# A change to a kernel

A Trainium2 kernel in raw Bass. Each change is traced through the code before it is run; then its result is given, and at the end why.

## The reference

~~~python
import numpy as np
import jax
import jax.numpy as jnp
def _softmax(x, axis=-1):
    return jax.nn.softmax(x, axis=axis)
def _gelu(x):
    return jax.nn.gelu(x, approximate=True)
def _silu(x):
    return jax.nn.silu(x)
def _sigmoid(x):
    return jax.nn.sigmoid(x)
def _layernorm(x, axis=-1, eps=1e-05):
    m = jnp.mean(x, axis=axis, keepdims=True)
    v = jnp.var(x, axis=axis, keepdims=True)
    return (x - m) / jnp.sqrt(v + eps)
def _scatter_add(tgt, idx, src, axis=0):
    return tgt.at[idx].add(src)
def _segment_sum(src, seg, n):
    return jax.ops.segment_sum(src, seg, n)
kernel_name = 'mk_cond_resid_d1_seqx_r2_b8e4bc'
def setup_inputs(seed: int=0):
    np.random.seed(seed)
    _w = jnp.asarray
    def _rec_inputs():
        import jax
        import jax.numpy as jnp
        _rk = jax.random.key(seed)
        x = 7.22e-05 + 1 * jax.random.normal(jax.random.fold_in(_rk, 1), (128, 128, 512), jnp.float32)
        _lenS = 128 - jax.random.randint(jax.random.fold_in(_rk, 7), (128,), 0, max(1, 128 // 4) + 1, jnp.int32)
        _lenS2 = 128 - jax.random.randint(jax.random.fold_in(_rk, 8), (128,), 0, max(1, 128 // 4) + 1, jnp.int32)
        cond_8 = jax.random.uniform(jax.random.fold_in(_rk, 11), (128, 8), jnp.float32, 0.0, 0.999837)
        return (x, cond_8)
    x, cond_8 = _rec_inputs()
    def _L0_cond_setup():
        import jax, jax.numpy as jnp
        import numpy as np
        key = jax.random.key(seed)
        k1, k2, k3, k4, k5 = jax.random.split(key, 5)
        B, N, T, O, G = (32, 128, 512, 512, 8)
        x = jax.random.normal(k1, (B, N, T), dtype=jnp.float32)
        y = jax.random.uniform(k2, (B, G), dtype=jnp.float32)
        weight = jax.random.normal(k3, (G, O, T), dtype=jnp.float32) * (1.0 / np.sqrt(T))
        mask = jax.random.uniform(k4, (O, T), dtype=jnp.float32)
        bias = jax.random.normal(k5, (O,), dtype=jnp.float32)
        return {'x': x, 'y': y, 'weight': weight, 'mask': mask, 'bias': bias}
    _L0_cond_all = _L0_cond_setup()
    _L0_cond_in = {k: v for k, v in _L0_cond_all.items() if k in ('weight', 'mask', 'bias')}
    del _L0_cond_all
    return {'x': x, 'cond_8': cond_8, 'L0_cond_weight': _L0_cond_in['weight'], 'L0_cond_mask': _L0_cond_in['mask'], 'L0_cond_bias': _L0_cond_in['bias']}
def reference(x, cond_8, L0_cond_weight, L0_cond_mask, L0_cond_bias):
    import jax
    import jax.numpy as jnp
    def _L0_cond_ref(x, y, weight, mask, bias):
        import jax, jax.numpy as jnp
        import numpy as np
        masked_w = weight * mask[None, :, :]
        w_bot = jnp.einsum('bg,got->bot', y, masked_w)
        return jnp.einsum('bnt,bot->bno', x, w_bot) + bias
    x = x + _L0_cond_ref(x, cond_8, L0_cond_weight, L0_cond_mask, L0_cond_bias)
    return x
_drawn_inputs = setup_inputs
def setup_inputs(seed=0):
    import zlib
    import numpy as np
    out = dict(_drawn_inputs(seed))
    spreads = {}
    factors = {}
    for name, (base, spread) in spreads.items():
        noise = np.random.default_rng([zlib.crc32(name.encode()), seed]).standard_normal(out[name].shape)
        drawn = base * np.exp(spread * noise) if base else spread * noise
        out[name] = jnp.asarray(drawn.astype(out[name].dtype))
    for name, factor in factors.items():
        out[name] = (out[name] * factor).astype(out[name].dtype)
    return out
~~~

## The kernel

This version passes the check below.

~~~python
import concourse.bass as bass
from concourse import mybir
from contextlib import ExitStack
P = 128
NB, NN, NT, NO, NG = 128, 128, 512, 512, 8
W = 32
SL = 256
SLICES = NO // SL
WINDOWS = NB // W
KT = NT // P
UNITS = WINDOWS * SLICES
GB = 2
GROUPS = W // GB
STEPS = UNITS * GROUPS
CO = 16
CS = SL // CO
BURSTS = UNITS * CS
TR = 32
TO = TR // NG
TILES = P // TR
BANK = 512
BANKS = 8
assert CS == GROUPS
XRING = 10
MASKN = 2
OUTB = 6
WARM = 7
HALF = CS // 2
EARLY = GROUPS // 2
SOON = 3
PIECES = [(0, _g, 0, HALF) for _g in range(EARLY)] + [(0, _g, HALF, CS) for _g in range(EARLY)]
PIECES += [(0, _g, 0, CS) for _g in range(EARLY, GROUPS)]
PIECES += [(_u, _g, 0, CS) for _u in range(1, UNITS) for _g in range(GROUPS)]
LAST = len(PIECES) - 1
DONE_WITH = {(_u, _g): _m for _m, (_u, _g, _, _) in enumerate(PIECES)}
def bursts_before(m):
    if m < EARLY:
        return {2: (8, 9), 4: (10, 11), 6: (12, 13), 7: (14, 15)}.get(m, ())
    n = m - EARLY
    if n == 0:
        return (CS,)
    return () if n % 2 else tuple(b for b in (n + CS - 1, n + CS) if b < BURSTS)
AHEAD = {1, 3, 5, 7, 8, 10, 12, 14}
OWN_X = 2 * EARLY + GROUPS - EARLY
X_LEAD = 4
TAKEN = [(_b, _j) for _b in range(HALF) for _j in range(TILES)]
for _m in range(LAST + 1):
    TAKEN += [(_b, _j) for _b in bursts_before(_m) for _j in range(TILES)] + [(_m, None)]
TAKEN.append((LAST + 1, None))
BANK_OF = {_key: _i for _i, _key in enumerate(TAKEN)}
def on_vector(b, j):
    return j == 3 or j == 1 and b not in BY_VECTOR[:3]
def parts_of(b):
    if b % CS < CS - 1 and b != HALF - 1:
        return tuple((j, 0, GROUPS) for j in range(TILES))
    return tuple((j, at, end) for at, end in ((0, SOON), (SOON, GROUPS)) for j in range(TILES))
BY_VECTOR = (0, 1, 3, 7)
BY_POOL = tuple(_c for _c in range(CS) if _c not in BY_VECTOR)
DONE, _count = {}, [0, 0]
for _b in range(BURSTS):
    for _j, _, _g in parts_of(_b):
        _count[on_vector(_b, _j)] += 1
        DONE[_b, _j, _g] = _count[on_vector(_b, _j)]
LAST_UNIT = (WINDOWS - 1) * GROUPS
LOAD_W_AT = {LAST_UNIT - GROUPS + 14 + _c: _c for _c in range(0, CS, 2)}
def cond_resid_kernel(nc: bass.Bass, x, xn, w, mask, bias, yblk, eye, out):
    fp32 = mybir.dt.float32
    bf16 = mybir.dt.bfloat16
    ALU = mybir.AluOpType
    ACT = mybir.ActivationFunctionType
    ctx = ExitStack()
    with ctx:
        def sb(name, shape, dt):
            return ctx.enter_context(nc.sbuf_tensor(name, shape, dt))
        def sem(name):
            return ctx.enter_context(nc.semaphore(name))
        wbot = sb("wbot", [P, CS * GROUPS * KT * GB * CO], fp32)
        sums = wbot[:, :].rearrange("p (i q k h o) -> p i q k h o", i=CS, q=GROUPS, k=KT, h=GB)
        wm = sb("wm", [P, CS, NT], fp32)
        xs = sb("xs", [P, XRING, GB, KT, NN], fp32)
        staged = sb("staged", [P, OUTB, BANK], fp32)
        mask_sb = sb("mask_sb", [P, MASKN, NT], fp32)
        bias_sb = sb("bias_sb", [P, NO], fp32)
        y_sb = sb("y_sb", [P, WINDOWS, W * TO], fp32)
        eye_sb = sb("eye_sb", [P, P // CO + 1, P], bf16)
        ones_sb = eye_sb[:, P // CO, :]
        first_mask = xs[:, 2:2 + CS // 2, :, :, :].rearrange("p a b k n -> p (a b) (k n)")
        zeros = staged[:, 0, :].bitcast(bf16)
        ps = [ctx.enter_context(nc.psum_tensor(f"ps{i}", [P, BANK], fp32)) for i in range(BANKS)]
        s_zeros = sem("s_zeros")
        s_y = sem("s_y")
        s_y_rest = sem("s_y_rest")
        s_blank = sem("s_blank")
        s_eye = sem("s_eye")
        s_bias = sem("s_bias")
        s_w = [sem(f"s_w{i}") for i in range(CS)]
        s_mask = [sem(f"s_mask{i}") for i in range(CS)]
        s_mul_v = sem("s_mul_v")
        s_mul_p = sem("s_mul_p")
        s_x = [sem(f"s_x{i}") for i in range(XRING)]
        s_xn = [sem(f"s_xn{i}") for i in range(OUTB)]
        s_xb = sem("s_xb")
        s_s1 = sem("s_s1")
        s_ev_v = sem("s_ev_v")
        s_ev_a = sem("s_ev_a")
        s_s2 = sem("s_s2")
        s_o = sem("s_o")
        s_out = [sem(f"s_out{i}") for i in range(OUTB)]
        block = ctx.enter_context(nc.Block())
        def tile_ready(eng, b, j):
            eng.wait_ge(s_s1, b * TILES + j + 1)
            if b >= CS:
                u, c = divmod(b, CS)
                eng.wait_ge(s_s2, DONE_WITH[u - 1, c] + 1)
        def tile_place(b, j, first, end):
            u, c = divmod(b, CS)
            o = slice(j * TO, (j + 1) * TO)
            if u % 2:
                return sums[:, first:end, c, :, :, o].rearrange("p g k h o -> p (k h) g o")
            return sums[:, c, first:end, :, :, o].rearrange("p g k h o -> p (k h) g o")
        def tile_sums(b, j, first, end):
            return ps[BANK_OF[b, j] % BANKS][:, :].rearrange("p (a g o) -> p a g o", g=GROUPS, o=TO)[:, :, first:end, :]
        def tile_evicted(eng, b, j, end):
            eng.wait_ge(s_ev_v if on_vector(b, j) else s_ev_a, DONE[b, j, end])
        def masked(eng, s, c):
            if s == 0 and c in BY_VECTOR:
                eng.wait_ge(s_mul_v, BY_VECTOR.index(c) + 1)
            else:
                eng.wait_ge(s_mul_p, len(BY_POOL) + c + 1 if s else BY_POOL.index(c) + 1)
        def multiply_mask(eng, s, c):
            lead = LEAD[c] if s == 0 else c - c % 2
            eng.wait_ge(s_w[lead], 16 * (s + 1))
            eng.wait_ge(s_mask[lead], 16 * (s + 1))
            by = first_mask[:, c, :] if s == 0 else mask_sb[:, c % MASKN, :]
            return eng.tensor_tensor(wm[:, c, :], wm[:, c, :], by, ALU.mult)
        def rows_of(array, m):
            u, g, c, end = PIECES[m]
            return array[u * GROUPS + g, :, c * CO * GB:end * CO * GB]
        def staged_of(m):
            u, g, c, end = PIECES[m]
            return staged[:, m % OUTB, 0:(end - c) * CO * GB]
        def stored(eng, m):
            eng.wait_ge(s_out[m % OUTB], 16 * (m // OUTB + 1))
        @block.sync
        def _(eng):
            def load_w(s, c, count):
                if s:
                    eng.wait_ge(s_s1, ((WINDOWS * s - 1) * CS + c + count) * TILES)
                eng.dma_start(wm[:, c:c + count, :], w[s, :, c:c + count, :]).then_inc(s_w[c], 16)
                if s:
                    if c >= MASKN:
                        masked(eng, s, c - 1)
                    eng.dma_start(mask_sb[:, 0:count, :], mask[s, :, c:c + count, :]).then_inc(s_mask[c], 16)
                elif c:
                    eng.dma_start(first_mask[:, c:c + count, :], mask[s, :, c:c + count, :]).then_inc(s_mask[c], 16)
            def load_x(n):
                if n >= XRING:
                    eng.wait_ge(s_s2, DONE_WITH[divmod(n - XRING, GROUPS)] + 1)
                elif n >= 2:
                    masked(eng, 0, n * 2 - 4)
                    masked(eng, 0, n * 2 - 3)
                u, g = divmod(n, GROUPS)
                eng.dma_start(xs[:, n % XRING, :, :, :], x[u % WINDOWS * GROUPS + g]).then_inc(s_x[n % XRING], 16)
            def load_xn(m):
                stored(eng, m - OUTB)
                eng.dma_start(staged_of(m), rows_of(xn, m)).then_inc(s_xn[m % OUTB], 16)
            for c in range(HALF):
                load_w(0, c, 1)
            load_x(0)
            load_x(1)
            load_w(0, 8, 2)
            load_x(2)
            load_x(3)
            load_w(0, 10, 2)
            load_x(4)
            load_x(5)
            load_w(0, 12, 2)
            load_x(6)
            load_w(0, 14, 2)
            for n in range(7, XRING):
                load_x(n)
            for n in range(XRING, STEPS):
                load_x(n)
                if n in LOAD_W_AT:
                    load_w(1, LOAD_W_AT[n], 2)
                m = DONE_WITH[divmod(n - XRING, GROUPS)] + X_LEAD
                if m >= OWN_X:
                    load_xn(m)
            for m in range(DONE_WITH[divmod(STEPS - 1 - XRING, GROUPS)] + X_LEAD + 1, LAST + 1):
                load_xn(m)
        @block.scalar
        def _(eng):
            def evict(b):
                for j, first, end in parts_of(b):
                    if not on_vector(b, j):
                        tile_ready(eng, b, j)
                        eng.activation(tile_place(b, j, first, end), tile_sums(b, j, first, end),
                                       ACT.Copy).then_inc(s_ev_a, 1)
            def store_out(m):
                eng.wait_ge(s_o, m + 1)
                eng.dma_start(rows_of(out, m), staged_of(m)).then_inc(s_out[m % OUTB], 16)
            def store_last():
                for h in range(GB):
                    eng.wait_ge(s_o, LAST + h + 1)
                    eng.dma_start(out[STEPS - 1, :, h * SL:(h + 1) * SL],
                                  staged[:, LAST % OUTB, h * SL:(h + 1) * SL]).then_inc(s_out[LAST % OUTB], 16)
            eng.dma_start(y_sb[:, 0, :], yblk[0]).then_inc(s_y, 16)
            eng.dma_start(first_mask[:, 0, :], mask[0, :, 0, :]).then_inc(s_mask[0], 16)
            eng.wait_ge(s_blank, 1)
            for j in range(TILES):
                eng.dma_start(eye_sb[j * TR:j * TR + TO, :, :].rearrange("p v t -> p (v t)").bitcast(fp32),
                              eye[j]).then_inc(s_eye, 16)
            for b in range(HALF):
                evict(b)
                if b == HALF - 3:
                    eng.dma_start(bias_sb[:, :], bass.AP(tensor=bias.tensor, offset=bias.offset,
                                                         ap=[[0, P], [1, NO]])).then_inc(s_bias, 16)
            kept = 0
            for m in range(LAST + 1):
                if m == 5:
                    eng.dma_start(y_sb[:, 1:WINDOWS, :],
                                  yblk[1:WINDOWS].rearrange("w p c -> p w c")).then_inc(s_y_rest, 16)
                for i, b in enumerate(bursts_before(m)):
                    evict(b)
                    if i == 0:
                        for t in range(kept, m):
                            store_out(t)
                        kept = m
                if m - kept >= 2:
                    for t in range(kept, m):
                        store_out(t)
                    kept = m
            for t in range(kept, LAST):
                store_out(t)
            store_last()
            for i in range(OUTB):
                count = len(range(i, LAST + 1, OUTB)) + (GB - 1 if i == LAST % OUTB else 0)
                eng.wait_ge(s_out[i], 16 * count)
        @block.gpsimd
        def _(eng):
            eng.memset(eye_sb[:, :, :].rearrange("p v t -> p (v t)").bitcast(fp32), 0.0).then_inc(s_blank, 1)
            for s in range(SLICES):
                for c in range(CS) if s else BY_POOL:
                    multiply_mask(eng, s, c).then_inc(s_mul_p, 1)
        @block.vector
        def _(eng):
            def evict(b):
                for j, first, end in parts_of(b):
                    if on_vector(b, j):
                        tile_ready(eng, b, j)
                        eng.tensor_copy(tile_place(b, j, first, end), tile_sums(b, j, first, end)).then_inc(s_ev_v, 1)
            def bias_of(m):
                u, g, c, end = PIECES[m]
                o = u // WINDOWS * SL + c * CO
                width = (end - c) * CO
                return bias_sb[:, o:o + width].unsqueeze(1).to_broadcast([P, GB, width])
            def by_batch(at):
                return at.rearrange("p (b o) -> p b o", b=GB)
            def add_bias_to_x(m):
                slot = m % OUTB
                eng.wait_ge(s_xn[slot], 16 * len(range(m, OWN_X - 1, -OUTB)))
                eng.tensor_tensor(by_batch(staged_of(m)), by_batch(staged_of(m)), bias_of(m), ALU.add).then_inc(s_xb, 1)
            def add_sums(m):
                if m == 0:
                    eng.wait_ge(s_bias, 16)
                if m >= OWN_X:
                    eng.wait_ge(s_xb, m - OWN_X + 1)
                elif m >= OUTB:
                    stored(eng, m - OUTB)
                if m < LAST:
                    eng.wait_ge(s_s2, m + 1)
                    at = by_batch(staged_of(m))
                    total = ps[BANK_OF[m, None] % BANKS][:, 0:staged_of(m).shape[1]]
                    eng.tensor_tensor(at, by_batch(total), at if m >= OWN_X else bias_of(m), ALU.add).then_inc(s_o, 1)
                    return
                for h in range(GB):
                    at = staged_of(m)[:, h * SL:(h + 1) * SL]
                    eng.wait_ge(s_s2, m + h + 1)
                    eng.tensor_tensor(at, ps[BANK_OF[m + h, None] % BANKS][:, 0:SL], at, ALU.add).then_inc(s_o, 1)
            eng.memset(staged[:, 0, :], 0.0).then_inc(s_zeros, 1)
            multiply_mask(eng, 0, 0).then_inc(s_mul_v, 1)
            for b in range(HALF):
                if b + 1 in BY_VECTOR:
                    multiply_mask(eng, 0, b + 1).then_inc(s_mul_v, 1)
                evict(b)
            for m in range(LAST + 1):
                for b in bursts_before(m):
                    evict(b)
                if OWN_X <= m + 2 <= LAST:
                    add_bias_to_x(m + 2)
                add_sums(m)
        @block.tensor
        def _(eng):
            def room(key):
                i = BANK_OF[key]
                if i >= BANKS:
                    b, j = TAKEN[i - BANKS]
                    if j is None:
                        eng.wait_ge(s_o, b + 1)
                    else:
                        tile_evicted(eng, b, j, GROUPS)
                return ps[i % BANKS]
            def burst(b):
                u, c = divmod(b, CS)
                s, win = divmod(u, WINDOWS)
                own = s * SL // P + c * CO // P
                rows = [slice(j * TR, (j + 1) * TR) for j in range(TILES)]
                bank = [ps[BANK_OF[b, j] % BANKS] for j in range(TILES)]
                ahead, behind = b in AHEAD, u == 0 and b not in AHEAD
                others = [k for k in range(KT) if k != own]
                def add_x():
                    if b == 0:
                        eng.wait_ge(s_eye, 16 * TILES)
                    for j in range(TILES):
                        if ahead:
                            room((b, j))
                        ins = eng.matmul(bank[j][:, own * P:(own + 1) * P], eye_sb[rows[j], c % (P // CO), :],
                                         ones_sb[rows[j], :], start=ahead, stop=behind)
                        if behind:
                            ins.then_inc(s_s1, 1)
                if b == 0:
                    eng.wait_ge(s_y, 16)
                if b == CS:
                    eng.wait_ge(s_y_rest, 16)
                if win == 0:
                    masked(eng, s, c)
                if ahead:
                    add_x()
                for k in [own] + others if ahead else others + [own]:
                    for j in range(TILES):
                        if not ahead and k == others[0]:
                            room((b, j))
                        ins = eng.matmul(bank[j][:, k * P:(k + 1) * P], wm[rows[j], c, k * P:(k + 1) * P],
                                         y_sb[rows[j], win, :], start=not (ahead and k == own),
                                         stop=not (behind and k == own))
                        if not behind and k == (others[-1] if ahead else own):
                            ins.then_inc(s_s1, 1)
                if behind:
                    add_x()
            def piece(m):
                u, g, c, end = PIECES[m]
                n = u * GROUPS + g
                width = (end - c) * CO
                eng.wait_ge(s_x[n % XRING], 16 * (n // XRING + 1))
                if g in (0, SOON):
                    for j in range(TILES):
                        tile_evicted(eng, u * CS + end - 1, j, GROUPS if g else SOON)
                bank = room((m, None))
                for h in range(GB):
                    if m == LAST and h:
                        bank = room((m + h, None))
                    at_h = 0 if m == LAST else h * width
                    for k in range(KT):
                        at = sums[:, g, c:end, k, h, :] if u % 2 else sums[:, c:end, g, k, h, :]
                        ins = eng.matmul(bank[:, at_h:at_h + width], xs[:, n % XRING, h, k, :], at,
                                         start=(k == 0), stop=(k == KT - 1))
                    if m == LAST or h == GB - 1:
                        ins.then_inc(s_s2, 1)
            eng.wait_ge(s_zeros, 1)
            for _ in range(WARM):
                eng.matmul(ps[BANKS - 1][:, :], zeros[:, 0:P], zeros[:, 0:BANK], start=True, stop=True)
            for b in range(HALF):
                burst(b)
            for m in range(LAST + 1):
                for b in bursts_before(m):
                    burst(b)
                piece(m)
LEAD = {_c: _c if _c < HALF else _c - _c % 2 for _c in range(CS)}
def kernel(x, cond_8, L0_cond_weight, L0_cond_mask, L0_cond_bias):
    import numpy as np
    import concourse.bacc as bacc
    from concourse.bass_utils import run_bass_kernel_spmd
    fp32 = mybir.dt.float32
    nc = bacc.Bacc("TRN2", target_bir_lowering=False, num_devices=1, dynamic_dma_scratch_size=64)
    y = np.asarray(cond_8).T
    a = {
        "x": np.asarray(x).reshape(NB // GB, GB, NN, KT, P).transpose(0, 4, 1, 3, 2),
        "xn": np.asarray(x).reshape(NB // GB, GB, NN, SLICES, SL).transpose(3, 0, 2, 1, 4).reshape(STEPS, NN, GB * SL),
        "w": np.asarray(L0_cond_weight).reshape(NG, SLICES, CS, CO, NT).transpose(1, 3, 0, 2, 4)
        .reshape(SLICES, P, CS, NT),
        "mask": np.broadcast_to(np.asarray(L0_cond_mask).reshape(SLICES, CS, CO, 1, NT).transpose(0, 2, 3, 1, 4),
                                (SLICES, CO, NG, CS, NT)).reshape(SLICES, P, CS, NT),
        "bias": np.asarray(L0_cond_bias),
    }
    blocks = np.zeros((WINDOWS, CO, NG, GB, GROUPS, TO), y.dtype)
    for o in range(CO):
        blocks[:, o, :, :, :, o % TO] = y.reshape(NG, WINDOWS, GROUPS, GB).transpose(1, 0, 3, 2)
    a["yblk"] = blocks.reshape(WINDOWS, P, W * TO)
    eye = np.zeros((TILES, TO, P // CO + 1, P), np.uint16)
    for j in range(TILES):
        for o in range(TO):
            eye[j, o, P // CO, o::TO] = 0x3F80
            for v in range(P // CO):
                eye[j, o, v, v * CO + j * TO + o] = 0x3F80
    a["eye"] = eye.reshape(TILES, TO, (P // CO + 1) * P).view(np.float32)
    arrays, aps = {}, {}
    for name, v in a.items():
        arrays[f"in_{name}"] = v = np.ascontiguousarray(v)
        aps[name] = nc.dram_tensor(f"in_{name}", v.shape, mybir.dt.from_np(v.dtype), kind="ExternalInput").ap()
    out = nc.dram_tensor("out", (STEPS, NN, GB * SL), fp32, kind="ExternalOutput").ap()
    cond_resid_kernel(nc, aps["x"], aps["xn"], aps["w"], aps["mask"], aps["bias"], aps["yblk"], aps["eye"], out)
    r = run_bass_kernel_spmd(nc, [arrays], core_ids=[0])
    got = r.results[0]["out"].reshape(SLICES, NB // GB, NN, GB, SL)
    full = np.ascontiguousarray(got.transpose(1, 3, 2, 0, 4)).reshape(NB, NN, NO)
    first = got[0, :EARLY].reshape(EARLY, NN, 2, GB, SL // 2).transpose(0, 3, 1, 2, 4)
    full[:EARLY * GB, :, :SL] = first.reshape(EARLY * GB, NN, SL)
    return full
~~~

## The check

Each version is built for the chip and then run in the instruction-level simulator with its race detector on. The run must end, and the outputs must be finite and agree with the reference within bounds. A version can fail by a data race, a semaphore race, a deadlock, NaN or inf, wrong values, a read of memory that it has not written, or a refusal by the build. The simulator fills memory that was never written with NaN and refuses most reads of bytes that still belong to an earlier tile.

## Change 1, to the kernel above

~~~diff
--- before.py
+++ after.py
@@ -27,42 +27,60 @@
 WARM = 7
 HALF = CS // 2
 EARLY = GROUPS // 2
-SOON = 3
 PIECES = [(0, _g, 0, HALF) for _g in range(EARLY)] + [(0, _g, HALF, CS) for _g in range(EARLY)]
 PIECES += [(0, _g, 0, CS) for _g in range(EARLY, GROUPS)]
 PIECES += [(_u, _g, 0, CS) for _u in range(1, UNITS) for _g in range(GROUPS)]
 LAST = len(PIECES) - 1
+ENDING = ((0, 0, SL), (1, 0, SL // 2), (1, SL // 2, SL))
 DONE_WITH = {(_u, _g): _m for _m, (_u, _g, _, _) in enumerate(PIECES)}
-def bursts_before(m):
-    if m < EARLY:
-        return {2: (8, 9), 4: (10, 11), 6: (12, 13), 7: (14, 15)}.get(m, ())
-    n = m - EARLY
-    if n == 0:
-        return (CS,)
-    return () if n % 2 else tuple(b for b in (n + CS - 1, n + CS) if b < BURSTS)
+PAIRS = (LAST + 1) // 2
+def bursts_in(p):
+    if p < EARLY // 2:
+        return {0: ((2, 8, 0, KT),),
+                1: ((0, 9, 0, 2), (1, 9, 2, KT), (2, 10, 0, KT)),
+                2: ((0, 11, 0, KT), (1, 12, 0, KT), (2, 13, 0, KT)),
+                3: ((0, 14, 0, KT), (2, 15, 0, KT))}[p]
+    b = 2 * p + 2 * CS - 26
+    if p == EARLY // 2 or b >= BURSTS:
+        return ()
+    if halved(p):
+        return ((1, b, 0, KT), (2, b + 1, 0, KT))
+    return ((0, b, 0, 2), (1, b, 2, KT), (2, b + 1, 0, KT))
+def halved(p):
+    u, g, _, _ = PIECES[2 * p]
+    return u > 0 and g == 0
+IN_PAIR = [bursts_in(_p) for _p in range(PAIRS)]
+PLAIN = 2 * (1 + max(_p for _p in range(PAIRS) if IN_PAIR[_p]))
+IN_PAIR_OF = {_b: _p for _p in range(PAIRS) for _, _b, _, _ in IN_PAIR[_p]}
+SOON = 2
+def bursts_of(p):
+    return sorted({b for _, b, _, _ in IN_PAIR[p]})
+def done_at(m):
+    return TILES * (m // 2 + 1) if m < PLAIN else TILES * PLAIN // 2 + m - PLAIN + 1
 AHEAD = {1, 3, 5, 7, 8, 10, 12, 14}
 OWN_X = 2 * EARLY + GROUPS - EARLY
-X_LEAD = 4
-TAKEN = [(_b, _j) for _b in range(HALF) for _j in range(TILES)]
-for _m in range(LAST + 1):
-    TAKEN += [(_b, _j) for _b in bursts_before(_m) for _j in range(TILES)] + [(_m, None)]
-TAKEN.append((LAST + 1, None))
-BANK_OF = {_key: _i for _i, _key in enumerate(TAKEN)}
+USED = [[], []]
+for _b in range(HALF):
+    USED[_b % 2].append(("burst", _b))
+for _p in range(PLAIN // 2):
+    USED[_p % 2].append(("pair", _p))
+    USED[1 - _p % 2] += [("burst", _b) for _b in bursts_of(_p)]
+FORMER = {_key: (_used[_i - 1] if _i else None) for _used in USED for _i, _key in enumerate(_used)}
 def on_vector(b, j):
-    return j == 3 or j == 1 and b not in BY_VECTOR[:3]
+    return j == 3 or j == 1 and b not in BY_VECTOR[:2]
 def parts_of(b):
     if b % CS < CS - 1 and b != HALF - 1:
         return tuple((j, 0, GROUPS) for j in range(TILES))
     return tuple((j, at, end) for at, end in ((0, SOON), (SOON, GROUPS)) for j in range(TILES))
-BY_VECTOR = (0, 1, 3, 7)
+BY_VECTOR = (0, 1, 3)
 BY_POOL = tuple(_c for _c in range(CS) if _c not in BY_VECTOR)
 DONE, _count = {}, [0, 0]
 for _b in range(BURSTS):
     for _j, _, _g in parts_of(_b):
         _count[on_vector(_b, _j)] += 1
         DONE[_b, _j, _g] = _count[on_vector(_b, _j)]
-LAST_UNIT = (WINDOWS - 1) * GROUPS
-LOAD_W_AT = {LAST_UNIT - GROUPS + 14 + _c: _c for _c in range(0, CS, 2)}
+SLICE_END = EARLY // 2 + WINDOWS * GROUPS // 2
+LOAD_W_AT = {SLICE_END - GROUPS + 2 + _c // 2 * 3 // 2: _c for _c in range(0, CS, 2)}
 def cond_resid_kernel(nc: bass.Bass, x, xn, w, mask, bias, yblk, eye, out):
     fp32 = mybir.dt.float32
     bf16 = mybir.dt.bfloat16
@@ -86,7 +104,7 @@
         ones_sb = eye_sb[:, P // CO, :]
         first_mask = xs[:, 2:2 + CS // 2, :, :, :].rearrange("p a b k n -> p (a b) (k n)")
         zeros = staged[:, 0, :].bitcast(bf16)
-        ps = [ctx.enter_context(nc.psum_tensor(f"ps{i}", [P, BANK], fp32)) for i in range(BANKS)]
+        ps = ctx.enter_context(nc.psum_tensor("ps", [P, BANKS, BANK], fp32))
         s_zeros = sem("s_zeros")
         s_y = sem("s_y")
         s_y_rest = sem("s_y_rest")
@@ -104,6 +122,7 @@
         s_ev_v = sem("s_ev_v")
         s_ev_a = sem("s_ev_a")
         s_s2 = sem("s_s2")
+        s_turn = [sem(f"s_turn{i}") for i in range(TILES)]
         s_o = sem("s_o")
         s_out = [sem(f"s_out{i}") for i in range(OUTB)]
         block = ctx.enter_context(nc.Block())
@@ -111,7 +130,10 @@
             eng.wait_ge(s_s1, b * TILES + j + 1)
             if b >= CS:
                 u, c = divmod(b, CS)
-                eng.wait_ge(s_s2, DONE_WITH[u - 1, c] + 1)
+                eng.wait_ge(s_s2, done_at(DONE_WITH[u - 1, c]))
+        def bank_of(b, j):
+            p = IN_PAIR_OF.get(b)
+            return (b % 2 if p is None else 1 - p % 2) * TILES + j
         def tile_place(b, j, first, end):
             u, c = divmod(b, CS)
             o = slice(j * TO, (j + 1) * TO)
@@ -119,7 +141,7 @@
                 return sums[:, first:end, c, :, :, o].rearrange("p g k h o -> p (k h) g o")
             return sums[:, c, first:end, :, :, o].rearrange("p g k h o -> p (k h) g o")
         def tile_sums(b, j, first, end):
-            return ps[BANK_OF[b, j] % BANKS][:, :].rearrange("p (a g o) -> p a g o", g=GROUPS, o=TO)[:, :, first:end, :]
+            return ps[:, bank_of(b, j), :].rearrange("p (a g o) -> p a g o", g=GROUPS, o=TO)[:, :, first:end, :]
         def tile_evicted(eng, b, j, end):
             eng.wait_ge(s_ev_v if on_vector(b, j) else s_ev_a, DONE[b, j, end])
         def masked(eng, s, c):
@@ -133,6 +155,8 @@
             eng.wait_ge(s_mask[lead], 16 * (s + 1))
             by = first_mask[:, c, :] if s == 0 else mask_sb[:, c % MASKN, :]
             return eng.tensor_tensor(wm[:, c, :], wm[:, c, :], by, ALU.mult)
+        def plain_bank(m):
+            return (m - PLAIN + PLAIN // 2 * TILES) % BANKS
         def rows_of(array, m):
             u, g, c, end = PIECES[m]
             return array[u * GROUPS + g, :, c * CO * GB:end * CO * GB]
@@ -155,7 +179,7 @@
                     eng.dma_start(first_mask[:, c:c + count, :], mask[s, :, c:c + count, :]).then_inc(s_mask[c], 16)
             def load_x(n):
                 if n >= XRING:
-                    eng.wait_ge(s_s2, DONE_WITH[divmod(n - XRING, GROUPS)] + 1)
+                    eng.wait_ge(s_s2, done_at(DONE_WITH[divmod(n - XRING, GROUPS)]))
                 elif n >= 2:
                     masked(eng, 0, n * 2 - 4)
                     masked(eng, 0, n * 2 - 3)
@@ -176,17 +200,20 @@
             load_x(5)
             load_w(0, 12, 2)
             load_x(6)
+            load_x(7)
             load_w(0, 14, 2)
-            for n in range(7, XRING):
+            for n in range(8, XRING):
                 load_x(n)
-            for n in range(XRING, STEPS):
+            for n in range(XRING, STEPS, 2):
+                m = DONE_WITH[divmod(n - XRING, GROUPS)]
+                if m + 4 >= OWN_X:
+                    load_xn(m + 4)
+                    load_xn(m + 5)
                 load_x(n)
-                if n in LOAD_W_AT:
-                    load_w(1, LOAD_W_AT[n], 2)
-                m = DONE_WITH[divmod(n - XRING, GROUPS)] + X_LEAD
-                if m >= OWN_X:
-                    load_xn(m)
-            for m in range(DONE_WITH[divmod(STEPS - 1 - XRING, GROUPS)] + X_LEAD + 1, LAST + 1):
+                load_x(n + 1)
+                if m // 2 in LOAD_W_AT:
+                    load_w(1, LOAD_W_AT[m // 2], 2)
+            for m in range(DONE_WITH[divmod(STEPS - XRING, GROUPS)] + 4, LAST + 1):
                 load_xn(m)
         @block.scalar
         def _(eng):
@@ -200,10 +227,10 @@
                 eng.wait_ge(s_o, m + 1)
                 eng.dma_start(rows_of(out, m), staged_of(m)).then_inc(s_out[m % OUTB], 16)
             def store_last():
-                for h in range(GB):
-                    eng.wait_ge(s_o, LAST + h + 1)
-                    eng.dma_start(out[STEPS - 1, :, h * SL:(h + 1) * SL],
-                                  staged[:, LAST % OUTB, h * SL:(h + 1) * SL]).then_inc(s_out[LAST % OUTB], 16)
+                for i, (h, o, end) in enumerate(ENDING):
+                    eng.wait_ge(s_o, LAST + i + 1)
+                    eng.dma_start(out[STEPS - 1, :, h * SL + o:h * SL + end],
+                                  staged[:, LAST % OUTB, h * SL + o:h * SL + end]).then_inc(s_out[LAST % OUTB], 16)
             eng.dma_start(y_sb[:, 0, :], yblk[0]).then_inc(s_y, 16)
             eng.dma_start(first_mask[:, 0, :], mask[0, :, 0, :]).then_inc(s_mask[0], 16)
             eng.wait_ge(s_blank, 1)
@@ -215,26 +242,20 @@
                 if b == HALF - 3:
                     eng.dma_start(bias_sb[:, :], bass.AP(tensor=bias.tensor, offset=bias.offset,
                                                          ap=[[0, P], [1, NO]])).then_inc(s_bias, 16)
-            kept = 0
-            for m in range(LAST + 1):
-                if m == 5:
+            for p in range(PLAIN // 2 + 1):
+                if p == 2:
                     eng.dma_start(y_sb[:, 1:WINDOWS, :],
                                   yblk[1:WINDOWS].rearrange("w p c -> p w c")).then_inc(s_y_rest, 16)
-                for i, b in enumerate(bursts_before(m)):
+                if p:
+                    store_out(2 * p - 2)
+                    store_out(2 * p - 1)
+                for b in bursts_of(p):
                     evict(b)
-                    if i == 0:
-                        for t in range(kept, m):
-                            store_out(t)
-                        kept = m
-                if m - kept >= 2:
-                    for t in range(kept, m):
-                        store_out(t)
-                    kept = m
-            for t in range(kept, LAST):
-                store_out(t)
+            for m in range(PLAIN, LAST):
+                store_out(m)
             store_last()
             for i in range(OUTB):
-                count = len(range(i, LAST + 1, OUTB)) + (GB - 1 if i == LAST % OUTB else 0)
+                count = len(range(i, LAST + 1, OUTB)) + (len(ENDING) - 1 if i == LAST % OUTB else 0)
                 eng.wait_ge(s_out[i], 16 * count)
         @block.gpsimd
         def _(eng):
@@ -268,103 +289,161 @@
                 elif m >= OUTB:
                     stored(eng, m - OUTB)
                 if m < LAST:
-                    eng.wait_ge(s_s2, m + 1)
+                    eng.wait_ge(s_s2, done_at(m))
                     at = by_batch(staged_of(m))
-                    total = ps[BANK_OF[m, None] % BANKS][:, 0:staged_of(m).shape[1]]
-                    eng.tensor_tensor(at, by_batch(total), at if m >= OWN_X else bias_of(m), ALU.add).then_inc(s_o, 1)
+                    if m < PLAIN:
+                        bank = m // 2 % 2 * TILES + m % 2 * GB
+                        total = ps[:, bank:bank + GB, 0:at.shape[2]]
+                    else:
+                        total = by_batch(ps[:, plain_bank(m), :])
+                    eng.tensor_tensor(at, total, at if m >= OWN_X else bias_of(m), ALU.add).then_inc(s_o, 1)
                     return
-                for h in range(GB):
-                    at = staged_of(m)[:, h * SL:(h + 1) * SL]
-                    eng.wait_ge(s_s2, m + h + 1)
-                    eng.tensor_tensor(at, ps[BANK_OF[m + h, None] % BANKS][:, 0:SL], at, ALU.add).then_inc(s_o, 1)
+                for i, (h, o, end) in enumerate(ENDING):
+                    at = staged_of(m)[:, h * SL + o:h * SL + end]
+                    eng.wait_ge(s_s2, done_at(m + i))
+                    eng.tensor_tensor(at, ps[:, plain_bank(m + i), 0:end - o], at, ALU.add).then_inc(s_o, 1)
             eng.memset(staged[:, 0, :], 0.0).then_inc(s_zeros, 1)
             multiply_mask(eng, 0, 0).then_inc(s_mul_v, 1)
             for b in range(HALF):
                 if b + 1 in BY_VECTOR:
                     multiply_mask(eng, 0, b + 1).then_inc(s_mul_v, 1)
                 evict(b)
-            for m in range(LAST + 1):
-                for b in bursts_before(m):
+            for p in range(PLAIN // 2 + 1):
+                if p:
+                    add_sums(2 * p - 2)
+                    add_sums(2 * p - 1)
+                bursts = bursts_of(p)
+                for b in bursts[:1]:
                     evict(b)
-                if OWN_X <= m + 2 <= LAST:
+                for m in (2 * p, 2 * p + 1):
+                    if m >= OWN_X:
+                        add_bias_to_x(m)
+                for b in bursts[1:]:
+                    evict(b)
+            for m in range(PLAIN, LAST + 1):
+                if m + 2 <= LAST:
                     add_bias_to_x(m + 2)
                 add_sums(m)
         @block.tensor
         def _(eng):
-            def room(key):
-                i = BANK_OF[key]
-                if i >= BANKS:
-                    b, j = TAKEN[i - BANKS]
-                    if j is None:
-                        eng.wait_ge(s_o, b + 1)
-                    else:
-                        tile_evicted(eng, b, j, GROUPS)
-                return ps[i % BANKS]
-            def burst(b):
+            def room(key, j):
+                former = FORMER[key]
+                if former is None:
+                    return
+                kind, at = former
+                if kind == "pair":
+                    eng.wait_ge(s_o, 2 * at + 2)
+                else:
+                    tile_evicted(eng, at, j, GROUPS)
+            def burst(b, step, end):
                 u, c = divmod(b, CS)
                 s, win = divmod(u, WINDOWS)
                 own = s * SL // P + c * CO // P
                 rows = [slice(j * TR, (j + 1) * TR) for j in range(TILES)]
-                bank = [ps[BANK_OF[b, j] % BANKS] for j in range(TILES)]
                 ahead, behind = b in AHEAD, u == 0 and b not in AHEAD
                 others = [k for k in range(KT) if k != own]
+                chunks = [own] + others if ahead else others + [own]
+                def at(j, k):
+                    return ps[:, bank_of(b, j), k * P:(k + 1) * P]
                 def add_x():
                     if b == 0:
                         eng.wait_ge(s_eye, 16 * TILES)
                     for j in range(TILES):
                         if ahead:
-                            room((b, j))
-                        ins = eng.matmul(bank[j][:, own * P:(own + 1) * P], eye_sb[rows[j], c % (P // CO), :],
+                            room(("burst", b), j)
+                        ins = eng.matmul(at(j, own), eye_sb[rows[j], c % (P // CO), :],
                                          ones_sb[rows[j], :], start=ahead, stop=behind)
                         if behind:
                             ins.then_inc(s_s1, 1)
-                if b == 0:
-                    eng.wait_ge(s_y, 16)
-                if b == CS:
-                    eng.wait_ge(s_y_rest, 16)
-                if win == 0:
-                    masked(eng, s, c)
-                if ahead:
-                    add_x()
-                for k in [own] + others if ahead else others + [own]:
+                if step == 0:
+                    if b == 0:
+                        eng.wait_ge(s_y, 16)
+                    if b == CS:
+                        eng.wait_ge(s_y_rest, 16)
+                    if win == 0:
+                        masked(eng, s, c)
+                    if ahead:
+                        add_x()
+                for k in chunks[step:end]:
                     for j in range(TILES):
-                        if not ahead and k == others[0]:
-                            room((b, j))
-                        ins = eng.matmul(bank[j][:, k * P:(k + 1) * P], wm[rows[j], c, k * P:(k + 1) * P],
+                        if not ahead and k == chunks[0]:
+                            room(("burst", b), j)
+                        ins = eng.matmul(at(j, k), wm[rows[j], c, k * P:(k + 1) * P],
                                          y_sb[rows[j], win, :], start=not (ahead and k == own),
                                          stop=not (behind and k == own))
-                        if not behind and k == (others[-1] if ahead else own):
+                        if not behind and k == chunks[-1]:
                             ins.then_inc(s_s1, 1)
-                if behind:
+                if end == KT and behind:
                     add_x()
-            def piece(m):
-                u, g, c, end = PIECES[m]
+            def group_ready(u, g, end):
                 n = u * GROUPS + g
-                width = (end - c) * CO
                 eng.wait_ge(s_x[n % XRING], 16 * (n // XRING + 1))
                 if g in (0, SOON):
+                    b = u * CS + end - 1
+                    soon = g == 0 and len(parts_of(b)) > TILES
                     for j in range(TILES):
-                        tile_evicted(eng, u * CS + end - 1, j, GROUPS if g else SOON)
-                bank = room((m, None))
-                for h in range(GB):
-                    if m == LAST and h:
-                        bank = room((m + h, None))
-                    at_h = 0 if m == LAST else h * width
+                        tile_evicted(eng, b, j, SOON if soon else GROUPS)
+            turns = [0]
+            def turn(p, t, c, end, opening, closing, last):
+                u, g, first, _ = PIECES[2 * p]
+                cols = slice((c - first) * CO, (end - first) * CO)
+                for k in range(KT):
+                    for i in range(TILES):
+                        j = (i + t) % TILES
+                        rows = slice(j * TR, (j + 1) * TR)
+                        gi, h = g + i // GB, i % GB
+                        if opening and k == 0 and c == first:
+                            room(("pair", p), i)
+                        if not opening and k == 0:
+                            eng.wait_ge(s_turn[i], turns[0])
+                        at = sums[rows, gi, c:end, k, h, :] if u % 2 else sums[rows, c:end, gi, k, h, :]
+                        ins = eng.matmul(ps[:, p % 2 * TILES + i, cols], xs[rows, (u * GROUPS + gi) % XRING, h, k, :], at,
+                                         start=opening and k == 0, stop=closing and k == KT - 1)
+                        if k == KT - 1:
+                            ins.then_inc(s_s2 if last else s_turn[i], 1)
+                turns[0] += 0 if last else 1
+            def pair(p):
+                u, g, c, end = PIECES[2 * p]
+                first_end = HALF if halved(p) else end
+                group_ready(u, g, first_end)
+                group_ready(u, g + 1, first_end)
+                for t in range(TILES):
+                    turn(p, t, c, first_end, t == 0, t == TILES - 1, t == TILES - 1 and not halved(p))
+                    for at, b, step, to in IN_PAIR[p]:
+                        if at == t:
+                            burst(b, step, to)
+                if halved(p):
+                    group_ready(u, g, end)
+                    for i in range(TILES):
+                        turn(p, i + TILES - 1, first_end, end, i == 0, i == TILES - 1, i == TILES - 1)
+            def plain_room(m):
+                i = m - PLAIN
+                if i < TILES:
+                    tile_evicted(eng, BURSTS - 1, i, GROUPS)
+                else:
+                    eng.wait_ge(s_o, PLAIN if i < BANKS else m - BANKS + 1)
+                return ps[:, plain_bank(m), :]
+            def plain(m):
+                u, g, c, end = PIECES[m]
+                group_ready(u, g, end)
+                for i, (h, o, to) in enumerate(ENDING if m == LAST else ((0, 0, SL), (1, 0, SL))):
+                    if m == LAST or i == 0:
+                        bank = plain_room(m + i)
+                    at_o = 0 if m == LAST else h * SL
                     for k in range(KT):
-                        at = sums[:, g, c:end, k, h, :] if u % 2 else sums[:, c:end, g, k, h, :]
-                        ins = eng.matmul(bank[:, at_h:at_h + width], xs[:, n % XRING, h, k, :], at,
-                                         start=(k == 0), stop=(k == KT - 1))
+                        ins = eng.matmul(bank[:, at_o:at_o + to - o], xs[:, (u * GROUPS + g) % XRING, h, k, :],
+                                         sums[:, g, o // CO:to // CO, k, h, :], start=(k == 0), stop=(k == KT - 1))
                     if m == LAST or h == GB - 1:
                         ins.then_inc(s_s2, 1)
             eng.wait_ge(s_zeros, 1)
             for _ in range(WARM):
-                eng.matmul(ps[BANKS - 1][:, :], zeros[:, 0:P], zeros[:, 0:BANK], start=True, stop=True)
+                eng.matmul(ps[:, BANKS - 1, :], zeros[:, 0:P], zeros[:, 0:BANK], start=True, stop=True)
             for b in range(HALF):
-                burst(b)
-            for m in range(LAST + 1):
-                for b in bursts_before(m):
-                    burst(b)
-                piece(m)
+                burst(b, 0, KT)
+            for p in range(PLAIN // 2):
+                pair(p)
+            for m in range(PLAIN, LAST + 1):
+                plain(m)
 LEAD = {_c: _c if _c < HALF else _c - _c % 2 for _c in range(CS)}
 def kernel(x, cond_8, L0_cond_weight, L0_cond_mask, L0_cond_bias):
     import numpy as np
~~~

### Trace

1. Hunks in order.
- Constants: `ENDING`, `bursts_in`, `halved`, `PLAIN`, `SOON = 2`, `done_at`, `FORMER`, `BY_VECTOR = (0, 1, 3)`, `LOAD_W_AT`.
- `ps` becomes one `[P, 8, 512]` tensor; four `s_turn` semaphores.
- `tile_ready`, `bank_of`, `tile_sums`, `plain_bank`: new `s_s2` values and banks.
- Sync: `load_x` wait, `load_x(7)` moved, loop in steps of two.
- Scalar: three-part last store, stores per pair, `y_rest` at `p == 2`.
- Vector: two-bank read in `add_sums`, new order.
- Tensor: `room`, split `burst`, `group_ready`, row-tiled `turn`, `pair`, `plain`.

2. Numbers. `LAST` = 135, `PAIRS` = 68. For p ≥ 5, b = 2p+6: p=5 gives 16, 17; p=60 gives 126, 127; p=4 none. `PLAIN` = 122; `bursts_of(61)` is empty and in range. `halved`: p = 12, 20, …, 60. Bursts finish in order 0..127, so `b * TILES + j + 1` on `s_s1` holds.

3. New operands in `turn`. `xs[rows, …]` and `sums[rows, …]` start on the same partition, 0/32/64/96, which the Trainium skill (TensorE: Matmul & The Clock Gate) names as legal tile positions. The output is 128 or 256 fp32 columns, inside one bank. `ps` is 16 KiB per partition, exactly PSUM.

4. Can two row tiles write one bank together? The Trainium skill (PSUM — Partial Sum Buffer) says this collides and software must order it. Within a turn bank i gets only tile (i+t)%4. At the next turn `eng.wait_ge(s_turn[i], turns[0])` precedes k=0. Pair 0: turns 0, 1, 2 raise each `s_turn[i]` to 1, 2, 3; turns 1, 2, 3 wait for 1, 2, 3; turn 3 increments `s_s2`. Pair 1 waits for 4, 5, 6. Each value is met only by the previous turn's k=3 matmul on that bank.

5. Halved pair 12. Turn 3 is not `last` and increments `s_turn`. The second half opens with no wait, at t = 3: bank i gets tile (i+3)%4, the tile that wrote it last, so no second row tile enters. Then t = 4, 5, 6 wait and cover the other tiles. Its `start` clears bits, not data; columns 0:128 are finished and get no further matmul. Columns 128:256 follow from `(c - first) * CO`.

6. Start flags of split bursts. Burst 9 is `behind`: chunks 0:2, a turn on the other bank set, then chunks 2:4 with `own` last and `add_x` directly after, so the bits of `own` are set when the identity accumulates. Bursts 8, 10, 12, 14 are `ahead` and unsplit.

7. Bank handover. Pair p uses set p%2, its bursts the other set. `FORMER`: pair 0 follows burst 6, burst 8 follows burst 7, pair 1 follows burst 8, burst 9 follows pair 0 (`s_o` ≥ 2), burst 10 follows 9. Pair 5 follows pair 3 (`s_o` ≥ 8), burst 16 follows pair 4 (`s_o` ≥ 10). `tile_evicted(eng, at, j, GROUPS)` names the last read of bank j. In `add_sums`, `m // 2 % 2 * TILES + m % 2 * GB` matches `gi, h = g + i // GB, i % GB`. It has one PSUM input, and `done_at(m)` = 4(p+1) requires all four banks.

8. Plain tail. `plain_bank(122)` = 244 % 8 = 4. Banks 4–7 last held burst 127: `tile_evicted(BURSTS - 1, i)`. Pieces 126–129 take banks 0–3 of pair 60: `s_o` ≥ 122. Piece 130 takes bank 4 and waits for 123, the sum of piece 122. Keys 135, 136, 137 take banks 1, 2, 3 with waits 128, 129, 130. `done_at` gives 245 for 122 and 258, 259, 260 for the three ending parts, one increment each. Unit 7 is odd, matching `sums[:, g, o // CO:to // CO, …]`.

9. Are `sums` written before they are read? Pair 0 waits for `DONE[7, j, 2]`, covering g = 0, 1; pair 1 (g=2) waits for `GROUPS`. Tile 0 is scalar and tile 3 vector, so both queues are counted. Pair 4 waits for burst 15 part one, pair 5 for the rest. Pair 12 first half: b = 23 has four parts, `soon` is false, `DONE[23, j, 16]` exists. Second half: b = 31, issued after turn 2. Piece 122 has g = 2 and waits for burst 127 whole.

10. Overwrite of `sums`. `DONE_WITH[u - 1, c]` = b − 8: bursts 16, 17 need pieces 8, 9 (pair 4); in general pair p−1, already complete on PE. The wait is both sufficient and reachable.

11. Sync loop. n=10: m=8. n=22: m=20, `load_xn` 24, 25 begin. n=126: m=124, loads 128, 129; the tail starts at `DONE_WITH[7, 6] + 4` = 130. No gap or repeat. `load_xn(m + 4)` waits for store m−2, which needs only pair m/2−1. `load_x(n)` waits for the last reader of slot n%10. `load_x(7)` waits for masks 10, 11, the occupants of slot 7, loaded earlier; masks 14, 15 go to slot 9, whose load waits for them.

12. `LOAD_W_AT` keys: 22, 23, 25, 26, 28, 29, 31, 32 for c = 0..14; m is always even, so each key is hit. The load needs burst 49+c (pair 21+c/2, at most the key) and is needed by burst 64+c (pair 29+c/2): 21 ≤ 22 < 29, 28 ≤ 32 < 36.

13. Masks. `BY_POOL` has 13 members including 7; `masked` indexes the same tuples, and vector multiplies 0, 1, 3.

14. Cycles? Vector trip p: sums of pair p−1, evict the first burst (which needed `s_o` ≥ 2p, just given), bias adds 2p, 2p+1, other evictions. Those `xn` come from sync trip m = 2p−4, behind pair p−3 only. Scalar stores need `s_o` ≥ 2p, then evicts. Pair 2's bursts 11, 12, 13 chain through evictions in order. Bias adds run 24..123, then 124..135, so `s_xb` ≥ m−23 guards the same-engine reread. `y_rest` is issued long before burst 16.

15. Stores. Pieces 0..121, 122..134, then three parts waiting for `s_o` 136, 137, 138. Slot 3 ends at 23 + 2 stores, as `count` says. Early pieces keep their `[h, 128]` layout for the host unpacking.

16. Weighing. No fault was found. The riskiest new access is accumulation into one bank by four row tiles, closed by `eng.wait_ge(s_turn[i], turns[0])` and, at the halved opening, by `i + TILES - 1` keeping the same tile. The version should pass.

Verdict before the run: it passes the check (chance of passing: 85 in 100).

### Result

The version passed the check. It also gave the right result on a Trainium2 chip.

## Why change 1 passed

A near version failed with a data race:

~~~text
PsumBankConflict: PSUM bank conflict (core 0): PE WRITE(ps) and the earlier PE WRITE(ps) both use PSUM bank 0, partitions 0-31, and nothing orders them: the earlier instruction is PE instruction #180 and engine PE is only synchronized with PE instructions through #167. PSUM collision: two Tensor Engine matmuls from different row tiles (stationary operands at SBUF partitions 0 and 32, tiling mode 32x128) write the same PSUM bank quadrant (partitions 0-127 and 0-127) without ordering. The PE array runs different row tiles of one tiling mode concurrently; on trn2 this is NRT error 1004 (PSUM_COLLISION) at 4 or more fp32 columns per matmul and silently wrong sums at 1-2 columns.
[cut]
~~~

From that version to this one:

~~~diff
--- before.py
+++ after.py
@@ -123,4 +123,5 @@
         s_ev_a = sem("s_ev_a")
         s_s2 = sem("s_s2")
+        s_turn = [sem(f"s_turn{i}") for i in range(TILES)]
         s_o = sem("s_o")
         s_out = [sem(f"s_out{i}") for i in range(OUTB)]
@@ -383,4 +384,5 @@
                     for j in range(TILES):
                         tile_evicted(eng, b, j, SOON if soon else GROUPS)
+            turns = [0]
             def turn(p, t, c, end, opening, closing, last):
                 u, g, first, _ = PIECES[2 * p]
@@ -393,9 +395,12 @@
                         if opening and k == 0 and c == first:
                             room(("pair", p), i)
+                        if not opening and k == 0:
+                            eng.wait_ge(s_turn[i], turns[0])
                         at = sums[rows, gi, c:end, k, h, :] if u % 2 else sums[rows, c:end, gi, k, h, :]
                         ins = eng.matmul(ps[:, p % 2 * TILES + i, cols], xs[rows, (u * GROUPS + gi) % XRING, h, k, :], at,
                                          start=opening and k == 0, stop=closing and k == KT - 1)
-                        if last and k == KT - 1:
-                            ins.then_inc(s_s2, 1)
+                        if k == KT - 1:
+                            ins.then_inc(s_s2 if last else s_turn[i], 1)
+                turns[0] += 0 if last else 1
             def pair(p):
                 u, g, c, end = PIECES[2 * p]
~~~

For pieces 0 to 121 the change splits each 128-partition contraction into four 32-partition row tiles, and `j = (i + t) % TILES` hands bank `p % 2 * TILES + i` to a different tile at every turn except the halved opening. The Trainium skill (PSUM — Partial Sum Buffer) states the deciding rule: different row tiles cannot access one bank at the same time, and software must synchronize them.

The near version incremented only `s_s2`, under `if last and k == KT - 1`, so nothing ordered one turn after another. Its message names bank 0 and stationary operands at partitions 0 and 32. That fits pair 0, where bank 0 gets tile 0 at t = 0 and tile 1 at t = 1, with no burst between them. The instruction numbers agree: 7 warm-up matmuls and 8 bursts of 20 end at #167, and the k = 3 matmul of turn 0 on bank 0 is the thirteenth after that, #180.

Here each k = 3 matmul of a turn that is not `last` increments `s_turn[i]`, and the next turn runs `eng.wait_ge(s_turn[i], turns[0])` before its k = 0 write. Pair 0 waits for 1, 2, 3. The increment sits on the matmul itself, so it fires on completion.

The second half of a halved pair opens without that wait, but `i + TILES - 1` starts at t = 3, the tile that wrote each bank last. The starting kernel's `piece` used all 128 partitions and needed neither.

The trace in hindsight. Step 4 decided it: it named the row-tile collision and closed it with the `s_turn` wait, and step 5 closed the unguarded halved opening. The near version's message confirms that this was the real risk. The recount agrees: `LAST` 135, `PLAIN` 122, `done_at` 245 and 258 to 260, `LOAD_W_AT` keys 22 to 32, 23 + 2 stores on slot 3.

To carry over. When a change makes matmuls from different row tiles of one tiling mode write one PSUM bank quadrant, list per bank the order of tiles, and check that at each change of tile there is a wait that implies the previous tile's last matmul is complete, direct as with `s_turn` or through another engine as with `s_o`, or an explicit drain. Program order on TensorE does not separate row tiles.
